# A change to a kernel

A Trainium2 kernel in raw Bass. Each change is traced through the code before it is run; then its result is given, and at the end why.

## The kernel

This version passes the check below. Parts that the changes do not touch are left out, as marked.

~~~python
from contextlib import ExitStack
import concourse.bass as bass
from concourse import mybir
P = 128
TQ = 4
QE = TQ * P
GQ = 4
GP = GQ // 2
CT = 4
CN = CT * P
HEADS = 8
RJ = 8
PARTS = 3
# ... lines 14 to 20 left out
I32 = mybir.dt.int32
# ... lines 22 to 28 left out
def wait(eng, sem, value):
    if isinstance(value, int) and value <= 0:
        return
    if isinstance(sem, Signal):
        eng.wait_ge(sem.sem, value + sem.base)
    else:
        eng.wait_ge(sem, value)
# ... lines 36 to 39 left out
        self.sem, self.base = sem, base
class Steps:
    def __init__(self, eng, sem, pin):
        self.eng, self.sem, self.n, self.pin = eng, sem, 0, pin
    def did(self, ins):
        ins.then_inc(self.sem, 1)
        self.n += 1
    def settle(self):
        self.eng.wait_ge(self.sem, self.n)
def gnn_kernel(nc, N, E, dims, a):
    F = dims["F"]
    NT, QT, ET = node_tiles(N), q_tiles(N), edge_tiles(E)
    NP, NPQ, EP = NT * P, QT * P, ET * P
    NQ, NG = ET // TQ, ET // TQ // GQ
    NC = -(-NT // CT)
    QC = -(-QT // CT)
    RP = ET // RJ
    D = F // HEADS
    F1 = F + 1
    KV, PAIR = 2 * F, 2 * F
    SC = F + HEADS
    AGG = SC + 1
    ACC = NP + QE
    assert RP <= P and F % 32 == 0 and AGG <= P
# ... lines 64 to 70 stand in the diff
        left = N - min(N, (c + 1) * CN)
        return -(-(E - left) // QE) - 1
    TAIL = ready(0) // GQ
# ... lines 74 to 77 left out
    with ctx:
        def sb(name, shape, dt=F32):
            return ctx.enter_context(nc.sbuf_tensor(name, shape, dt))
        def sem(name):
            return ctx.enter_context(nc.semaphore(name))
        def sems(name, n):
# ... lines 84 to 90 stand in the diff
        h_table = dram("h_table", (NP, F))
        rank_rows = dram("rank_rows", (NQ, QE), BF16)
        keep_rows = dram("keep_rows", (NQ, QE), BF16)
        deg_row = dram("deg_row", (NT, P))
        ident = sb("ident", [P, P])
# ... lines 96 to 101 left out
        src_lo = sb("src_lo", [P, ET])
        src_hi = sb("src_hi", [P, ET])
# ... lines 104 to 107 left out
        part_max = sb("part_max", [P, 2])
# ... lines 109 to 123 stand in the diff
        w2_t = sb("w2_t", [F, F1])
        ib_t = sb("ib_t", [F, F1])
        row_one = sb("row_one", [F, F1])
        center = sb("center", [F, F])
        w3_c = sb("w3_c", [F, F])
# ... lines 129 to 134 left out
        bn_par = sb("bn_par", [F, 4])
        gamma = sb("gamma", [F1, F])
        beta = sb("beta", [P, F])
# ... lines 138 to 140 left out
        msg = sb("msg", [P, 2, TQ, AGG])
# ... lines 142 to 163 left out
        at = 0
# ... lines 165 to 168 left out
        attr = carve(GQ * QE)[0:F1].rearrange("f (k e) -> f k e", k=GQ)
# ... lines 170 to 172 left out
        at = 0
        keep_row = carve(GQ * QE // 2)[0:F].bitcast(BF16).rearrange("f (k e) -> f k e", k=GQ)
        scanned = carve(2 * QE)[0:F].rearrange("f (k e) -> f k e", k=2)
# ... lines 176 to 179 left out
        weight_col = src_hi
        x_cols = acc_max[0:F1, 0:NPQ]
# ... lines 182 to 192 stand in the diff
        keep_b = prep[2][0:RP, W // 2:W].bitcast(BF16)
# ... lines 194 to 200 stand in the diff
        gathered = acc_max[:, 4 * F + 2 * P:4 * F + 2 * P + 2 * CT * F].rearrange("p (b t f) -> p b t f", b=2, t=CT)
        bank = [ctx.enter_context(nc.psum_tensor(f"bank{n}", [P, 512], F32)) for n in range(8)]
# ... lines 203 to 205 left out
        beta_row = bank[7][:, 256:256 + F]
        def quad(b, w):
            return b[:, 0:TQ * w].rearrange("p (j f) -> p j f", j=TQ)
# ... lines 209 to 211 left out
        iota_over_hi = bank[7][:, 0:NT].rearrange("p (o e) -> p o e", o=1).to_broadcast([P, TQ, NT])
        made, made_col = sem("made"), sem("made_col")
        ready_v, ready_p = sem("ready_v"), sem("ready_p")
# ... lines 215 to 224 stand in the diff
        idx_in = sems("idx_in", GP)
        rows_in = sems("rows_in", GQ)
        attr_in, rank_in, keep_in = sems("attr_in", GP), sems("rank_in", GP), sems("keep_in", GP)
# ... lines 228 to 254 left out
        c_mm, c_leak, c_act, c_scale, c_table, c_outs = sem("c_mm"), sem("c_leak"), sem("c_act"), sem("c_scale"), sem("c_table"), sems("c_outs", 2)
        u_x, u_turned, u_cols, u_mm, u_done = (sem(f"u_{n}") for n in ("x", "turned", "cols", "mm", "done"))
# ... lines 257 to 263 stand in the diff
                if loop:
                    with eng.Fori(lo, hi) as i:
                        body(i, kind)
                else:
# ... lines 268 to 273 stand in the diff
        def side_tile(q, kind):
            return kind and (not isinstance(q, int) or q < NT)
        def static(q):
            return isinstance(q, int)
# ... lines 278 to 282 left out
        def load_idx(sp, g, h):
            sp.dma_start(src_idx[:, 2 * h:2 * h + 2, :], a["src_cols"][bass.ds(g * 2, 2)].rearrange("q p t -> p q t")).then_inc(idx_in[h], 16)
        def next_idx(sp, s, i, h):
            for k in (2 * h, 2 * h + 1):
                wait(sp, rows_in[k], s.rows + (i + 1) * 16 * TQ)
            sp.sem_inc(pin_sp, 1)
# ... lines 289 to 298 stand in the diff
                sp.dma_start(q_win[:, k, j, :], q_table[bass.ds(first[j], P), :]).then_inc(win_in[k], 16)
# ... lines 300 to 313 left out
        def _(sp):
# ... lines 315 to 372 stand in the diff
                for h in range(GP):
# ... lines 374 to 389 stand in the diff
            wait(sp, deg_copied, 1)
# ... lines 391 to 448 left out
        def _(pool):
            pool.memset(ident[:], 0.0).then_inc(made, 1)
            pool.wait_ge(made, 1)
            pool.affine_select(out=ident[:], in_=ident[:], compare_op=ALU.not_equal, fill=1.0, base=0,
                               pattern=[[-1, P]], channel_multiplier=1).then_inc(made, 1)
            pool.iota(iota_s[:], [[1, P]], base=0, channel_multiplier=0, allow_small_or_imprecise_dtypes=True).then_inc(made_col, 1)
# ... lines 455 to 466 stand in the diff
                wait(pool, relu_outs[b], 16 * len(range(b, NC, 2)))
# ... lines 468 to 471 left out
            for b in range(2):
                wait(pool, d_outs[b], 16 * len(range(b, NC, 2)))
# ... lines 474 to 482 stand in the diff
                pe.wait_ge(ready_v, 2 if c == 0 else 3)
                if c == 4:
# ... lines 485 to 510 stand in the diff
                return at
            def window(out, nrow, at, left, right):
                for j in range(TQ):
                    here = bass.ds(at[j], P) if j else slice(0, P)
                    mm = pe.matmul(out[0:nrow, here], left(j), right(j), start=(j == 0), stop=(j == TQ - 1), skip_group_check=True)
                return mm
            s0 = passes[0]
            def factors(q, i, k, js):
                if 0 in js:
                    wait(pe, attr_in[k // 2], (i + 1) * 16)
                    wait(pe, msg_done, q - 1)
# ... lines 522 to 528 stand in the diff
                if TQ - 1 in js:
                    mm.then_inc(q_done, 1)
            def aggregate0(q, k):
                at = offsets(q)
# ... lines 533 to 535 left out
                window(bank[4], AGG, at, lambda j: msg[:, k % 2, j, :], lambda j: same[:, k % 2, j, :]).then_inc(s0.agg_done.sem, 1)
            same0_ready = s0.same_done
# ... lines 538 to 543 stand in the diff
            def turn_x(c):
                wait(pe, a_x, c + 1)
                wait(pe, a_relu, c)
                for m, t in enumerate(tiles_of(c)):
                    tr = pe.transpose(bank[6][0:F, m * P:(m + 1) * P], x_nodes[:, t, :], ident[:])
                tr.then_inc(a_turned_x, 1)
# ... lines 550 to 560 stand in the diff
                    q = i * GQ + k
                    if not (static(q) and q == 0):
# ... lines 563 to 573 left out
                    if more:
# ... lines 575 to 581 stand in the diff
                    turn_sums(c)
# ... lines 583 to 594 left out
            def back(q, k):
                wait(pe, scan_done, q + 1)
                wait(pe, peak_done, q)
                if static(q):
# ... lines 599 to 605 stand in the diff
                wait(pe, s1.same_done, q + 1)
                wait(pe, s1.copied, q)
                window(bank[2], F, at, lambda j: rows[:, k, j, 0:F], lambda j: same[:, k % 2, j, :]).then_inc(s1.agg_done.sem, 1)
            def count(q, k):
                wait(pe, hot_done, q + 1)
                for j in range(TQ):
                    mm = pe.matmul(hist, hot_lo[:, k % 2, j, :], hot_hi[:, k % 2, j, :], start=(static(q) and q == 0 and j == 0),
# ... lines 613 to 620 left out
            def norm_parts(c):
                here = slice(c * CN, c * CN + len(tiles_of(c)) * P)
                n = len(tiles_of(c)) * P
# ... lines 624 to 632 stand in the diff
                    q = i * GQ + k
                    behind = not (static(q) and q == 0)
# ... lines 635 to 710 left out
            for c in ripe(NQ, 1):
                wait(pe, s3.copied, ready(c) + 1)
# ... lines 713 to 748 stand in the diff
                act.sem_inc(pin_act, 1)
                act.mul(part[0:nrow, k % 2:k % 2 + 1], dst[0:nrow, bass.ds(first, 1)], cont[0:nrow, bass.ds(q, 1)]).then_inc(counts(held), 1)
# ... lines 751 to 755 left out
                act.activation(dst[0:nrow, bass.ds(first, 1)], src[0:nrow, 0:1], ACT.Identity,
                               bias=part[0:nrow, k % 2:k % 2 + 1]).then_inc(counts(copied), 1)
# ... lines 758 to 765 stand in the diff
# ... lines 766 to 793 left out
            def first_pass(i, kind):
                for k in range(GQ):
# ... lines 796 to 799 left out
                    act.activation(msg[:, k % 2, :, F:SC], score[:], ACT.Exp).then_inc(exp_done, 1)
                    if not (static(q) and q == 0):
# ... lines 802 to 808 stand in the diff
# ... lines 809 to 918 left out
        def _(dve):
# ... lines 920 to 931 stand in the diff
                dve.tensor_tensor(rank_b.rearrange("p (j e) -> p j e", j=RJ), by_tile, by_tile[:, :, 0:1].to_broadcast([RP, RJ, P]),
                                  ALU.subtract).then_inc(ranked, 1)
                dve.tensor_tensor(keep_b, edge_i, prev_i, ALU.is_equal).then_inc(ranked, 1)
            def edge_columns():
                dve.wait_ge(s_cols, 48)
                st.did(dve.tensor_tensor(rank_last[:], rank_col[:].bitcast(I32), rank_last[:].bitcast(I32), ALU.not_equal))
                st.settle()
                st.did(dve.tensor_tensor(rank_col[:], rank_col[:].bitcast(I32), first_b, ALU.subtract))
                st.settle()
                st.did(dve.scalar_tensor_tensor(out=rank_last[:], in0=rank_col[:], scalar=1.0, in1=rank_last[:], op0=ALU.add, op1=ALU.mult))
                st.settle()
                st.did(dve.tensor_scalar(rank_last[:], rank_last[:], -1.0, None, ALU.add))
                dve.wait_ge(s_first, 16)
                dve.wait_ge(s_quads, 32)
                by_quad = starts[:].rearrange("o (q t) -> o q t", t=TQ)
                dve.tensor_tensor(offs[:].rearrange("o (q t) -> o q t", t=TQ), by_quad, by_quad[:, :, 0:1].to_broadcast([1, NQ, TQ]),
                                  ALU.subtract).then_inc(offs_done, 1)
                dve.tensor_tensor(cont[:], quad_i[:, 0, :], quad_i[:, 1, :], ALU.is_equal).then_inc(offs_done, 1)
# ... lines 950 to 956 stand in the diff
                dve.memset(ws2_t[:, F:F1], 0.0)
# ... lines 958 to 993 stand in the diff
# ... lines 994 to 1007 left out
            def norm_of(c, root, r, s):
# ... lines 1009 to 1012 left out
                if s is not None:
                    st.did(dve.scalar_tensor_tensor(out=s, in0=moments[:, c % 2, 0:n, 0], scalar=-1.0, in1=r, op0=ALU.mult, op1=ALU.mult))
                    st.settle()
            def nodes1(c):
# ... lines 1017 to 1022 stand in the diff
                st.settle()
                st.did(dve.reciprocal(z_inv[:, 0:n, :], z_inv[:, 0:n, :]))
# ... lines 1025 to 1038 left out
            def first_pass(i, kind):
                for k in range(GQ):
# ... lines 1041 to 1058 left out
                    dve.tensor_tensor(heads(msg[:, k % 2, :, 0:F]), heads(rows[:, k, :, F:KV]),
# ... lines 1060 to 1073 stand in the diff
                for c in ripe(slot, 1):
# ... lines 1075 to 1170 left out
            def nodes4(c):
# ... lines 1172 to 1174 left out
                for m, t in enumerate(tiles):
                    b = (bank[0], bank[1], bank[5], bank[6])[2 * (c % 2) + m // 2][:, (m % 2) * 2 * F:(m % 2 + 1) * 2 * F]
                    ins = dve.scalar_tensor_tensor(out=xu[:, t, :], in0=b, scalar=c_in[:, t:t + 1], in1=xu[:, t, :], op0=ALU.mult, op1=ALU.add)
# ... lines 1178 to 1209 left out
            def sum5(c):
# ... lines 1211 to 1213 left out
                for m, t in enumerate(tiles):
                    ins = dve.scalar_tensor_tensor(out=h_new[:, c % 2, m, :], in0=centred(c)[m][:, F:2 * F], scalar=r_all[:, t:t + 1],
# ... lines 1216 to 1256 left out
            dve.wait_ge(s_weight, 16)
# ... lines 1258 to 1267 stand in the diff
    src, dst = np.asarray(inputs["src"]), np.asarray(inputs["dst"])
    attr, weight = np.asarray(inputs["edge_attr_96"]), np.asarray(inputs["edge_weight"])
# ... lines 1270 to 1278 left out
    before = np.full((et * P,), -1, dst.dtype)
    before[1:] = dp[:-1]
    after = np.full((et * P,), -1, dst.dtype)
    after[:-1] = dp[1:]
    tiles = dp.reshape(et, P)
    return n, e, f, {
# ... lines 1285 to 1291 left out
        "quad_first": np.ascontiguousarray(tiles[::TQ, 0]).reshape(1, et // TQ),
        "quad_before": np.ascontiguousarray(before.reshape(et, P)[::TQ, 0]).reshape(1, et // TQ),
# ... lines 1294 to 1300 stand in the diff
    from concourse.bass_utils import run_bass_kernel_spmd as _run
# ... lines 1302 to 1310 left out
~~~

## The check

Each version is built for the chip and then run in the instruction-level simulator with its race detector on. The run must end, and the outputs must be finite and agree with the reference within bounds. A version can fail by a data race, a semaphore race, a deadlock, NaN or inf, wrong values, a read of memory that it has not written, or a refusal by the build. The simulator fills memory that was never written with NaN and refuses most reads of bytes that still belong to an earlier tile. The race detector takes semaphore waits and drains, with what follows from them, as order. Queue order serves between TensorE's matmuls and transposes, except in the row-tile case below; on another engine it does not order a compute instruction's write after an earlier compute instruction's read, whatever the distance. It also counts as data races, when nothing orders them, two engines on one PSUM bank and 32-partition quadrant, reads included; two matmuls from different row tiles of one tiling mode into one bank and quadrant; and two Pool instructions in which different Q7 cores both read or both write the same 16 partitions, the cores being counted from each operand's start partition. A wait on an engine's compute instruction covers its earlier compute instructions. Most reads of SBUF or PSUM bytes last written under another tensor's name are refused, padding included.

## Change 1, to the kernel above

~~~diff
--- before.py
+++ after.py
@@ -64,7 +64,7 @@
     def tiles_of(c, n=NT):
         return range(c * CT, min(n, (c + 1) * CT))
     def upper(c):
-        return sum(len(tiles_of(m, QT)) > 2 for m in range(c + 1))
+        return sum(len(tiles_of(m)) > 2 for m in range(c + 1))
     def valid(c):
         return min(N, (c + 1) * CN) - c * CN
     def ready(c):
@@ -84,7 +84,7 @@
             return [sem(f"{name}{m}") for m in range(n)]
         def dram(name, shape, dt=F32):
             return nc.dram_tensor(name, shape, dt, kind="Internal").ap()
-        kv_table = dram("kv_table", (NPQ, KV))
+        kv_table = dram("kv_table", (NP, KV))
         q_table = dram("q_table", (NPQ, PARTS * F), BF16)
         pair_table = dram("pair_table", (NP, PAIR))
         ci_table = dram("ci_table", (NP, F))
@@ -109,15 +109,10 @@
         acc = sb("acc", [P, ACC])
         acc_max = sb("acc_max", [P, ACC])
         spare = sb("spare", [P, 2 * NP])
-        w_qkv = sb("w_qkv", [F1, 3 * F])
-        w_e = sb("w_e", [F1, F])
-        w_pool = sb("w_pool", [F1, F])
-        w_s1 = sb("w_s1", [F, F])
-        w_s2 = sb("w_s2", [F, F])
-        w_n1 = sb("w_n1", [F, F])
-        w_n2 = sb("w_n2", [F, F])
-        w_2 = sb("w_2", [F1, F])
-        w_3 = sb("w_3", [F, F])
+        weights = sb("weights", [F1, 11 * F])
+        w_q, w_e, w_pool, w_2 = (weights[:, m * F:(m + 1) * F] for m in (2, 3, 4, 5))
+        w_kv = weights[:, 0:2 * F]
+        w_s1, w_s2, w_n1, w_n2, w_3 = (weights[0:F, m * F:(m + 1) * F] for m in range(6, 11))
         ws1_t = sb("ws1_t", [F, F1])
         ws2_t = sb("ws2_t", [F, F1])
         wn1_t = sb("wn1_t", [F, F])
@@ -182,11 +177,15 @@
         x_turn = spare[0:F1, 0:NP]
         r_wide = spare[0:F, NP:2 * NP]
         xu = spare[:, 0:NT * 2 * F].rearrange("p (t w) -> p t w", t=NT)
-        q_all = spare[:, 0:QC * CT * PARTS * F // 2].bitcast(BF16).rearrange("p (c t w) -> p c t w", c=QC, t=CT)
-        at = QC * CT * PARTS * F // 2
+        at = NP
         W = RJ * P
         prep = [spare[:, at + m * W:at + (m + 1) * W] for m in range(3)]
         assert at + 3 * W + ET + 2 * NQ <= 2 * NP
+        QB = 4
+        q_words = CT * PARTS * F // 2
+        assert QB * q_words + 2 * CT * F <= 3 * W
+        q_all = spare[:, at:at + QB * q_words].bitcast(BF16).rearrange("p (b t w) -> p b t w", b=QB, t=CT)
+        q_full = spare[:, at + QB * q_words:at + QB * q_words + 2 * CT * F].rearrange("p (b t w) -> p b t w", b=2, t=CT)
         edge_i = prep[0][0:RP].bitcast(I32)
         prev_i = prep[1][0:RP].bitcast(I32)
         rank_b = prep[2][0:RP, 0:W // 2].bitcast(BF16)
@@ -194,7 +193,6 @@
         first_b = spare[:, at + 3 * W:at + 3 * W + ET].bitcast(I32)
         quad_i = spare[:, at + 3 * W + ET:at + 3 * W + ET + 2 * NQ].bitcast(I32).rearrange("p (m q) -> p m q", m=2)
         kv_out = acc[:, 0:3 * CT * KV].rearrange("p (b t w) -> p b t w", b=3, t=CT)
-        q_full = acc[:, 3 * CT * KV:3 * CT * KV + 2 * CT * F].rearrange("p (b t w) -> p b t w", b=2, t=CT)
         x_two = acc_max[:, 0:2 * F].rearrange("p (k f) -> p k f", k=2)
         x_two_t = acc_max[0:F1, 2 * F:2 * F + 2 * P].rearrange("f (k e) -> f k e", k=2)
         x_plus = acc_max[:, 2 * F + 2 * P:4 * F + 2 * P].rearrange("p (k f) -> p k f", k=2)
@@ -215,10 +213,11 @@
         pin_act, pin_dve, pin_sp, pin_pool = sem("pin_act"), sem("pin_dve"), sem("pin_sp"), sem("pin_pool")
         seq = sem("seq")
         x_in = sems("x_in", 5)
-        s_qkv, s_edges, s_first, s_cols, s_src, s_quads = (sem(f"s_{n}") for n in ("qkv", "edges", "first", "cols", "src", "quads"))
-        s_weights, s_nodes, s_weight = sem("s_weights"), sem("s_nodes"), sem("s_weight")
+        s_kv, s_edges, s_first, s_cols, s_src, s_quads = (sem(f"s_{n}") for n in ("kv", "edges", "first", "cols", "src", "quads"))
+        s_weights, s_rows, s_nodes, s_weight = sem("s_weights"), sem("s_rows"), sem("s_nodes"), sem("s_weight")
         kv_mm, kv_act, kv_dve, kv_outs = sem("kv_mm"), sem("kv_act"), sem("kv_dve"), sems("kv_outs", 3)
-        q_mm, q_scaled, q_rest, q_mid, q_split, q_out = (sem(f"q_{n}") for n in ("mm", "scaled", "rest", "mid", "split", "out"))
+        q_mm, q_scaled, q_rest, q_mid, q_split = (sem(f"q_{n}") for n in ("mm", "scaled", "rest", "mid", "split"))
+        q_outs = sems("q_outs", QB)
         ranked, rows_out, prep_done = sem("ranked"), sem("rows_out"), sem("prep_done")
         offs_done = sem("offs_done")
         turned_w, copied_w, prod_w, rhs_done = (sem(n) for n in ("turned_w", "copied_w", "prod_w", "rhs_done"))
@@ -257,7 +256,11 @@
         d_mm, d_sum, d_scale, d_table, d_outs = sem("d_mm"), sem("d_sum"), sem("d_scale"), sem("d_table"), sems("d_outs", 2)
         v_plus, v_done, ones_row = sem("v_plus"), sem("v_done"), sem("ones_row")
         e_mm, e_sum, e_scale, e_table, e_outs = sem("e_mm"), sem("e_sum"), sem("e_scale"), sem("e_table"), sems("e_outs", 2)
-        W_LOADS = 8 + 3 + 4 + 4
+        QUERIES = 6
+        PREP = 16
+        assert QC - QUERIES + 2 <= PREP - 4 and PREP % GQ == 0
+        def query(q):
+            return q + QUERIES if isinstance(q, int) and q + QUERIES < QC else None
         block = ctx.enter_context(nc.Block())
         def rolled(eng, body, parts):
             for lo, hi, loop, kind in parts:
@@ -268,6 +271,7 @@
                     for i in range(lo, hi):
                         body(i, kind)
         PLAIN = [(0, 1, False, True), (1, TAIL, True, True), (TAIL, NG, False, True)]
+        FIRST = [(0, PREP // GQ, False, True), (PREP // GQ, TAIL, True, True), (TAIL, NG, False, True)]
         SIDE = NT // GQ
         WITH_SIDE = [(0, 1, False, True), (1, SIDE, True, True), (SIDE, SIDE + 1, False, True),
                      (SIDE + 1, TAIL, True, False), (TAIL, NG, False, False)]
@@ -289,10 +293,19 @@
             load_idx(sp, h if static(i) and i == NG - 1 else i * GP + GP + h, h)
         def load_attr(sp, g, h):
             sp.dma_start(attr[0:F, 2 * h:2 * h + 2, :], a["attr_cols"][:, bass.ds(g * (2 * QE), 2 * QE)]).then_inc(attr_in[h], 16)
+        def load_rank(sp, g, h):
             sp.dma_start(rank_row[:, 2 * h:2 * h + 2, :], pair_row(rank_rows, g).to_broadcast([P, 2 * QE])).then_inc(rank_in[h], 16)
         def load_keep(sp, g, h):
             sp.dma_start(keep_row[:, 2 * h:2 * h + 2, :], pair_row(keep_rows, g).to_broadcast([F, 2 * QE])).then_inc(keep_in[h], 16)
+        def store_query(sp, c):
+            n = len(tiles_of(c, QT))
+            wait(sp, q_split, c + 1)
+            sp.dma_start(q_table.rearrange("(t p) w -> p t w", p=P)[:, c * CT:c * CT + n, :],
+                         q_all[:, c % QB, 0:n, :]).then_inc(q_outs[c % QB], 16)
         def load_windows(sp, q, k):
+            if static(q):
+                c = min(q, QC - 1)
+                wait(sp, q_outs[c % QB], (c // QB + 1) * 16)
             _, first = nc.values_load_multi_w_load_instructions(starts[0:1, bass.ds(q * TQ, TQ)], engines=[sp.engine],
                                                                 min_val=0, max_val=NPQ - P)
             for j in range(TQ):
@@ -315,58 +328,49 @@
             edges = (0, CN, 4 * CN, 7 * CN, 10 * CN, NPQ)
             def load_x(m):
                 sp.dma_start(x_cols[0:F, edges[m]:edges[m + 1]], a["x_cols"][:, edges[m]:edges[m + 1]]).then_inc(x_in[m], 16)
-            load_x(0)
-            for m, (w, b) in enumerate((("L0_gnn_Wq", "L0_gnn_bq"), ("L0_gnn_Wk", "L0_gnn_bk"),
-                                        ("L0_gnn_Wv", "L0_gnn_bv"))):
-                sp.dma_start(w_qkv[0:F, m * F:(m + 1) * F], a[w]).then_inc(s_qkv, 16)
-                sp.dma_start(w_qkv[F:F1, m * F:(m + 1) * F], a[b].rearrange("(o f) -> o f", o=1)).then_inc(s_qkv, 16)
-            for m in range(1, 5):
+            sp.dma_start(w_kv, a["weights"][:, 0:2 * F]).then_inc(s_kv, 16)
+            for m in range(5):
                 load_x(m)
             sp.dma_start(edge_i, a["dst_tiles"].rearrange("(p j) e -> p (j e)", j=RJ)).then_inc(s_edges, 16)
             sp.dma_start(prev_i, a["dst_before"].rearrange("(p j) e -> p (j e)", j=RJ)).then_inc(s_edges, 16)
             sp.dma_start(starts[:], a["tile_first"]).then_inc(s_first, 16)
+            sp.dma_start(weights[:, 2 * F:11 * F], a["weights"][:, 2 * F:11 * F]).then_inc(s_weights, 16)
             sp.dma_start(first_b, a["tile_first"].to_broadcast([P, ET])).then_inc(s_cols, 16)
             sp.dma_start(rank_col[:].bitcast(I32), a["dst_cols"]).then_inc(s_cols, 16)
             sp.dma_start(rank_last[:].bitcast(I32), a["dst_next"]).then_inc(s_cols, 16)
             sp.dma_start(quad_i[:, 0, :], a["quad_first"].to_broadcast([P, NQ])).then_inc(s_quads, 16)
             sp.dma_start(quad_i[:, 1, :], a["quad_before"].to_broadcast([P, NQ])).then_inc(s_quads, 16)
-            for c in range(QC):
+            sp.dma_start(beta[:], a["L3_gnn_beta"].rearrange("(o f) -> o f", o=1).to_broadcast([P, F])).then_inc(s_rows, 16)
+            load_idx(sp, 0, 0)
+            load_idx(sp, 1, 1)
+            for c in range(NC):
                 wait(sp, kv_act, c + 1)
                 wait(sp, kv_dve, upper(c))
-                n = len(tiles_of(c, QT))
+                n = len(tiles_of(c))
                 sp.dma_start(kv_table.rearrange("(t p) w -> p t w", p=P)[:, c * CT:c * CT + n, :],
                              kv_out[:, c % 3, 0:n, :]).then_inc(kv_outs[c % 3], 16)
-            load_idx(sp, 0, 0)
-            load_idx(sp, 1, 1)
-            wait(sp, ranked, 2)
-            sp.dma_start(rank_rows.rearrange("(p r) e -> p (r e)", p=RP), rank_b).then_inc(rows_out, 16)
-            sp.dma_start(keep_rows.rearrange("(p r) e -> p (r e)", p=RP), keep_b).then_inc(rows_out, 16)
-            for c in range(QC):
-                wait(sp, q_split, c + 1)
-                n = len(tiles_of(c, QT))
-                sp.dma_start(q_table.rearrange("(t p) w -> p t w", p=P)[:, c * CT:c * CT + n, :],
-                             q_all[:, c, 0:n, :]).then_inc(q_out, 16)
-            sp.dma_start(src_lo[:].bitcast(I32).rearrange("p (g t) -> p g t", t=TQ), a["src_cols"].rearrange("g p t -> p g t")).then_inc(s_src, 16)
-            for t, w, b in ((w_e, "L0_gnn_We", "L0_gnn_be"), (w_pool, "L1_gnn_W_pool", "L1_gnn_b_pool"),
-                            (w_2, "L2_gnn_weight", "L2_gnn_bias"), (w_s1, "L1_gnn_W_self1", None),
-                            (w_s2, "L1_gnn_W_self2", None), (w_n1, "L1_gnn_W_neigh1", None),
-                            (w_n2, "L1_gnn_W_neigh2", None), (w_3, "L3_gnn_W", None)):
-                sp.dma_start(t[0:F, :], a[w]).then_inc(s_weights, 16)
-                if b:
-                    sp.dma_start(t[F:F1, :], a[b].rearrange("(o f) -> o f", o=1)).then_inc(s_weights, 16)
-            for m, v in enumerate(("L1_gnn_g1", "L1_gnn_g2", "L1_gnn_beta1", "L1_gnn_beta2")):
-                sp.dma_start(bn_par[:, m:m + 1], a[v].rearrange("(f o) -> f o", o=1)).then_inc(s_weights, 16)
-            sp.dma_start(ib_t[:, F:F1], a["L3_gnn_bias"].rearrange("(f o) -> f o", o=1)).then_inc(s_weights, 16)
-            sp.dma_start(gamma[:], a["L3_gnn_gamma"].rearrange("(o f) -> o f", o=1).to_broadcast([F1, F])).then_inc(s_weights, 16)
-            sp.dma_start(beta[:], a["L3_gnn_beta"].rearrange("(o f) -> o f", o=1).to_broadcast([P, F])).then_inc(s_weights, 16)
-            sp.dma_start(rhs_u[F:F1, 0:F], a["L2_gnn_bias"].rearrange("(o f) -> o f", o=1)).then_inc(s_weights, 16)
+                if c == 5:
+                    wait(sp, ranked, 2)
+                    sp.dma_start(rank_rows.rearrange("(p r) e -> p (r e)", p=RP), rank_b).then_inc(rows_out, 16)
+                    sp.dma_start(keep_rows.rearrange("(p r) e -> p (r e)", p=RP), keep_b).then_inc(rows_out, 16)
+                if c == 8:
+                    wait(sp, ready_v, 5)
+                    for h in range(GP):
+                        load_attr(sp, h, h)
             sp.wait_ge(s_first, 16)
             sp.wait_ge(rows_out, 32)
-            sp.wait_ge(q_out, 16 * QC)
             for h in range(GP):
-                load_attr(sp, h, h)
-                for k in (2 * h, 2 * h + 1):
-                    load_windows(sp, k, k)
+                load_rank(sp, h, h)
+            for q in range(GQ):
+                store_query(sp, q)
+                load_windows(sp, q, q)
+            for c in range(GQ, QUERIES):
+                store_query(sp, c)
+            sp.dma_start(src_lo[:].bitcast(I32).rearrange("p (g t) -> p g t", t=TQ), a["src_cols"].rearrange("g p t -> p g t")).then_inc(s_src, 16)
+            sp.dma_start(bn_par[:], a["columns"]).then_inc(s_rows, 16)
+            sp.dma_start(ib_t[:, F:F1], a["L3_gnn_bias"].rearrange("(f o) -> f o", o=1)).then_inc(s_rows, 16)
+            sp.dma_start(gamma[:], a["L3_gnn_gamma"].rearrange("(o f) -> o f", o=1).to_broadcast([F1, F])).then_inc(s_rows, 16)
+            sp.dma_start(rhs_u[F:F1, 0:F], a["L2_gnn_bias"].rearrange("(o f) -> o f", o=1)).then_inc(s_rows, 16)
             sp.dma_start(x_nodes[:], a["x_nodes"]).then_inc(s_nodes, 16)
             s = passes[0]
             def first_pass(i, kind):
@@ -374,16 +378,21 @@
                     g = i * GP + h
                     next_idx(sp, s, i, h)
                     if not (static(i) and i == NG - 1):
+                        for k in (2 * h, 2 * h + 1):
+                            c = query(i * GQ + k if static(i) else i)
+                            if c is not None:
+                                store_query(sp, c)
                         wait(sp, q_done, g * 2 + 2)
                         sp.sem_inc(pin_sp, 1)
                         load_attr(sp, g + GP, h)
+                        load_rank(sp, g + GP, h)
                         for k in (2 * h, 2 * h + 1):
                             load_windows(sp, i * GQ + GQ + k, k)
                     if static(i):
                         for slot in (2 * g, 2 * g + 1):
                             for c in ripe(slot, 2):
                                 store_pair(sp, c)
-            rolled(sp, first_pass, PLAIN)
+            rolled(sp, first_pass, FIRST)
             for slot in (NQ, NQ + 1):
                 for c in ripe(slot, 2):
                     store_pair(sp, c)
@@ -455,12 +464,12 @@
             pool.iota(iota_col[:], [[0, 1]], base=0, channel_multiplier=1, allow_small_or_imprecise_dtypes=True).then_inc(made_col, 1)
             pool.wait_ge(made_col, 2)
             for n, (tile, value) in enumerate(((x_cols[F:F1, 4 * CN:NPQ], 1.0), (row_one[:], 0.0), (row_one[:, F:F1], 1.0),
-                                               (msg[:, :, :, SC:AGG], 1.0), (acc[:, 3 * CT * KV + 2 * CT * F:ACC], 0.0))):
+                                               (msg[:, :, :, SC:AGG], 1.0), (acc[:, 3 * CT * KV:ACC], 0.0), (x_turn[F:F1, :], 1.0))):
                 wait(pool, ready_p, n)
                 pool.memset(tile, value).then_inc(ready_p, 1)
-            pool.wait_ge(ready_p, 5)
+            pool.wait_ge(ready_p, 6)
             for b in range(3):
-                wait(pool, kv_outs[b], 16 * len(range(b, QC, 3)))
+                wait(pool, kv_outs[b], 16 * len(range(b, NC, 3)))
             edge_pass_pool(pool, passes[0], kv_table, KV, msg_done)
             for b in range(2):
                 wait(pool, x_outs[b], 16 * len(range(b, NC, 2)))
@@ -474,9 +483,8 @@
             edge_pass_pool(pool, passes[3], h_table, F, passes[3].agg_done)
         @block.tensor
         def _(pe):
-            pe.wait_ge(s_qkv, 16 * 6)
-            for c in range(QC):
-                mine = list(tiles_of(c, QT))
+            pe.wait_ge(s_kv, 16)
+            for c in range(NC):
                 for m, lo in enumerate((0, 1, 4, 7, 10)):
                     if c == lo:
                         pe.wait_ge(x_in[m], 16)
@@ -485,26 +493,33 @@
                     pe.wait_ge(ready_p, 1)
                 wait(pe, kv_act, c - 1)
                 wait(pe, kv_dve, upper(c - 2))
-                for m, t in enumerate(mine):
+                for m, t in enumerate(tiles_of(c)):
                     mm = pe.matmul(bank[2 * (c % 2) + m // 2][:, (m % 2) * KV:(m % 2 + 1) * KV], x_cols[:, t * P:(t + 1) * P],
-                                   w_qkv[:, F:3 * F], start=True, stop=True)
+                                   w_kv, start=True, stop=True)
                 mm.then_inc(kv_mm, 1)
+            pe.wait_ge(s_weights, 16)
+            def queries(c):
                 wait(pe, q_scaled, c - 1)
-                for m, t in enumerate(mine):
-                    mm = pe.matmul(bank[4 + c % 2][:, m * F:(m + 1) * F], x_cols[:, t * P:(t + 1) * P], w_qkv[:, 0:F], start=True, stop=True)
+                for m, t in enumerate(tiles_of(c, QT)):
+                    mm = pe.matmul(bank[5 + c % 2][:, m * F:(m + 1) * F], x_cols[:, t * P:(t + 1) * P], w_q, start=True, stop=True)
                 mm.then_inc(q_mm, 1)
-            pe.wait_ge(s_weights, 16 * W_LOADS)
-            pe.wait_ge(made, 2)
-            pe.wait_ge(prep_done, 1)
-            pe.wait_ge(kv_act, QC)
-            pe.wait_ge(kv_dve, upper(QC - 1))
-            for m, w in enumerate((w_s1, w_s2, w_n1)):
-                pe.transpose(bank[6][0:F, m * F:(m + 1) * F], w[:], ident[0:F, 0:F])
-            pe.transpose(bank[6][0:F, 3 * F:3 * F + F1], w_2[:], ident[0:F1, 0:F1])
-            pe.matmul(bank[3][0:F, 0:F], center[:], w_3[:], start=True, stop=True).then_inc(turned_w, 1)
-            pe.wait_ge(copied_w, 1)
-            pe.matmul(bank[6][0:F1, 0:F], w2_t[:], w3_c[:], start=True, stop=True)
-            pe.matmul(bank[6][0:F1, F:2 * F], ib_t[:], center[:], start=True, stop=True).then_inc(prod_w, 1)
+            for c in range(QUERIES):
+                queries(c)
+            pe.wait_ge(kv_act, NC)
+            pe.wait_ge(kv_dve, upper(NC - 1))
+            def turn_weights():
+                pe.wait_ge(made, 2)
+                pe.wait_ge(prep_done, 1)
+                pe.wait_ge(s_rows, 16 * 5)
+                pe.wait_ge(q_scaled, QC)
+                for m, w in enumerate((w_s1, w_s2, w_n1)):
+                    pe.transpose(bank[6][0:F, m * F:(m + 1) * F], w, ident[0:F, 0:F])
+                pe.transpose(bank[6][0:F, 3 * F:3 * F + F1], w_2, ident[0:F1, 0:F1])
+                pe.matmul(bank[5][0:F, 0:F], center[:], w_3, start=True, stop=True).then_inc(turned_w, 1)
+            def fold_weights():
+                pe.wait_ge(copied_w, 1)
+                pe.matmul(bank[6][0:F1, 0:F], w2_t[:], w3_c[:], start=True, stop=True)
+                pe.matmul(bank[6][0:F1, F:2 * F], ib_t[:], center[:], start=True, stop=True).then_inc(prod_w, 1)
             def offsets(q):
                 _, at = nc.values_load_multi_w_load_instructions(offs[0:1, bass.ds(q * TQ, TQ)], engines=[pe.engine],
                                                                  min_val=0, max_val=QE - P)
@@ -522,7 +537,7 @@
                     wait(pe, pick_done, q + 1)
                     wait(pe, win_in[k], (i + 1) * 16 * TQ)
                 for j in js:
-                    pe.matmul(quad(bank[k % 2], F)[:, j, :], attr[:, k, j * P:(j + 1) * P], w_e[:], start=True, stop=True)
+                    pe.matmul(quad(bank[k % 2], F)[:, j, :], attr[:, k, j * P:(j + 1) * P], w_e, start=True, stop=True)
                     for m in range(PARTS):
                         mm = pe.matmul(quad(bank[2 + k % 2], F)[:, j, :], pick[:, k % 2, j * P:(j + 1) * P],
                                        q_win[:, k, j, m * F:(m + 1) * F], start=(m == 0), stop=(m == PARTS - 1))
@@ -538,6 +553,7 @@
             def turn_sums(c):
                 wait(pe, s0.copied, ready(c) + 1)
                 wait(pe, a_sum, c)
+                pe.wait_ge(rhs_done, 1)
                 for m, t in enumerate(tiles_of(c)):
                     tr = pe.transpose(bank[5][:, m * AGG:(m + 1) * AGG], acc[0:AGG, t * P:(t + 1) * P], ident[0:AGG, 0:AGG])
                 tr.then_inc(a_turned, 1)
@@ -550,11 +566,10 @@
             def pool_x(c):
                 wait(pe, a_cols, c + 1)
                 for m, t in enumerate(tiles_of(c)):
-                    mm = pe.matmul(bank[6][:, m * F:(m + 1) * F], x_turn[:, t * P:(t + 1) * P], w_pool[:], start=True, stop=True)
+                    mm = pe.matmul(bank[6][:, m * F:(m + 1) * F], x_turn[:, t * P:(t + 1) * P], w_pool, start=True, stop=True)
                 mm.then_inc(a_pool, 1)
             pe.wait_ge(offs_done, 2)
-            pe.wait_ge(rhs_done, 1)
-            pe.wait_ge(ready_v, 5)
+            pe.wait_ge(ready_v, 6)
             factors(0, 0, 0, range(TQ))
             def first_pass(i, kind):
                 for k in range(GQ):
@@ -575,7 +590,13 @@
                         factors(*ahead, range(2, TQ))
                     for c in late:
                         pool_x(c)
-            rolled(pe, first_pass, PLAIN)
+                    if query(q) is not None:
+                        queries(query(q))
+                    if static(q) and q == QC - QUERIES:
+                        turn_weights()
+                    if static(q) and q == QC - QUERIES + 1:
+                        fold_weights()
+            rolled(pe, first_pass, FIRST)
             aggregate0(NQ - 1, GQ - 1)
             for slot in (NQ, NQ + 1):
                 for c in ripe(slot, 1):
@@ -599,7 +620,7 @@
                     for c in ripe(q, 2):
                         wait(pe, b_stat, c + 1)
                 for j in range(TQ):
-                    mm = pe.matmul(quad(bank[3], F)[:, j, :], scanned[:, k % 2, j * P:(j + 1) * P], w_n2[:], start=True, stop=True)
+                    mm = pe.matmul(quad(bank[3], F)[:, j, :], scanned[:, k % 2, j * P:(j + 1) * P], w_n2, start=True, stop=True)
                 mm.then_inc(back_done, 1)
             def sums(q, k):
                 at = offsets(q)
@@ -624,9 +645,9 @@
                 wait(pe, b_mean, c + 1)
                 wait(pe, max_copied, ready(c) + 1)
                 wait(pe, b_stat, c)
-                pe.matmul(bank[5][0:F, 0:n], w_s1[:], x_turn[0:F, here], start=True, stop=False)
-                pe.matmul(bank[5][0:F, 0:n], w_n1[:], acc[0:F, here], start=False, stop=True)
-                pe.matmul(bank[3][0:F, 0:n], w_s2[:], x_turn[0:F, here], start=True, stop=False)
+                pe.matmul(bank[5][0:F, 0:n], w_s1, x_turn[0:F, here], start=True, stop=False)
+                pe.matmul(bank[5][0:F, 0:n], w_n1, acc[0:F, here], start=False, stop=True)
+                pe.matmul(bank[3][0:F, 0:n], w_s2, x_turn[0:F, here], start=True, stop=False)
                 pe.matmul(bank[3][0:F, 0:n], ident[0:F, 0:F], acc_max[0:F, here], start=False, stop=True).then_inc(b_mm, 1)
             def second_pass(i, kind):
                 for k in range(GQ):
@@ -713,36 +734,42 @@
                 products(c, F1, rhs_5, e_sum, e_mm)
         @block.scalar
         def _(act):
-            def mid(c):
+            for c in range(NC):
+                n = min(2, len(tiles_of(c)))
+                wait(act, kv_mm, c + 1)
+                wait(act, kv_outs[c % 3], c // 3 * 16)
+                act.copy(kv_out[:, c % 3, 0:n, :], bank[2 * (c % 2)][:, 0:n * KV].rearrange("p (t w) -> p t w", t=n)).then_inc(kv_act, 1)
+            def queries(c):
+                n = len(tiles_of(c, QT))
+                wait(act, q_mm, c + 1)
+                wait(act, q_split, c - 1)
+                wait(act, q_outs[c % QB], c // QB * 16)
+                src = bank[5 + c % 2][:, 0:n * F].rearrange("p (t w) -> p t w", t=n)
+                act.mul(q_full[:, c % 2, 0:n, :], src, float(D) ** -0.5)
+                act.mul(q_all[:, c % QB, 0:n, 0:F], src, float(D) ** -0.5).then_inc(q_scaled, 1)
+            def middles(c):
                 n = len(tiles_of(c, QT))
                 wait(act, q_rest, c + 1)
-                act.copy(q_all[:, c, 0:n, F:2 * F], q_full[:, c % 2, 0:n, :]).then_inc(q_mid, 1)
-            for c in range(QC):
-                n = len(tiles_of(c, QT))
-                wait(act, kv_mm, c + 1)
-                wait(act, kv_outs[c % 3], c // 3 * 16)
-                act.copy(kv_out[:, c % 3, 0:2, :], bank[2 * (c % 2)][:, 0:2 * KV].rearrange("p (t w) -> p t w", t=2)).then_inc(kv_act, 1)
-                wait(act, q_mm, c + 1)
-                wait(act, q_split, c - 1)
-                src = bank[4 + c % 2][:, 0:n * F].rearrange("p (t w) -> p t w", t=n)
-                act.mul(q_full[:, c % 2, 0:n, :], src, float(D) ** -0.5)
-                act.mul(q_all[:, c, 0:n, 0:F], src, float(D) ** -0.5).then_inc(q_scaled, 1)
+                act.copy(q_all[:, c % QB, 0:n, F:2 * F], q_full[:, c % 2, 0:n, :]).then_inc(q_mid, 1)
+            act.wait_ge(rows_out, 32)
+            for c in range(QUERIES):
+                queries(c)
                 if c > 0:
-                    mid(c - 1)
-            mid(QC - 1)
-            act.wait_ge(turned_w, 1)
-            act.copy(ws1_t[:, 0:F], bank[6][0:F, 0:F])
-            act.copy(ws2_t[:, 0:F], bank[6][0:F, F:2 * F])
-            act.copy(wn1_t[:], bank[6][0:F, 2 * F:3 * F])
-            act.copy(w2_t[:], bank[6][0:F, 3 * F:3 * F + F1])
-            act.copy(rhs_u[0:F, F:2 * F], bank[3][0:F, 0:F])
-            act.copy(beta_row, beta[:])
-            act.copy(w3_c[:], bank[3][0:F, 0:F]).then_inc(copied_w, 1)
-            act.wait_ge(prod_w, 1)
-            act.copy(rhs_4[:, F:2 * F], bank[6][0:F, 0:F])
-            act.copy(rhs_4[:, 0:F], w_2[0:F, :])
-            act.copy(rhs_u[F:F1, F:2 * F], bank[6][F:F1, 0:F])
-            act.copy(rhs_5[:, 0:F], bank[6][0:F1, F:2 * F]).then_inc(rhs_done, 1)
+                    middles(c - 1)
+            def copy_weights():
+                act.wait_ge(turned_w, 1)
+                act.copy(ws1_t[:, 0:F], bank[6][0:F, 0:F])
+                act.copy(ws2_t[:, 0:F], bank[6][0:F, F:2 * F])
+                act.copy(wn1_t[:], bank[6][0:F, 2 * F:3 * F])
+                act.copy(w2_t[:], bank[6][0:F, 3 * F:3 * F + F1])
+                act.copy(rhs_u[0:F, F:2 * F], bank[5][0:F, 0:F])
+                act.copy(w3_c[:], bank[5][0:F, 0:F]).then_inc(copied_w, 1)
+            def copy_folded():
+                act.wait_ge(prod_w, 1)
+                act.copy(rhs_4[:, F:2 * F], bank[6][0:F, 0:F])
+                act.copy(rhs_4[:, 0:F], w_2[0:F, :])
+                act.copy(rhs_u[F:F1, F:2 * F], bank[6][F:F1, 0:F])
+                act.copy(rhs_5[:, 0:F], bank[6][0:F1, F:2 * F]).then_inc(rhs_done, 1)
             def spread(q, k, dst, nrow, src, part, summed, held, copied):
                 first = act.value_load(starts[0:1, bass.ds(q * TQ, 1)], min_val=0, max_val=N)
                 wait(act, copied, q)
@@ -758,8 +785,8 @@
             s0 = passes[0]
             act.wait_ge(s_first, 16)
             act.wait_ge(offs_done, 2)
-            act.wait_ge(ready_p, 5)
-            act.wait_ge(ready_v, 5)
+            act.wait_ge(ready_p, 6)
+            act.wait_ge(ready_v, 6)
             def spread0(q, k):
                 spread(q, k, acc, AGG, bank[4], part_sum, s0.agg_done, s0.held, s0.copied)
             def root(c, var, done, of=None, out=None):
@@ -802,7 +829,15 @@
                         spread0(q - 1, (k - 1) % GQ)
                     if static(q):
                         nodes1(q)
-            rolled(act, first_pass, PLAIN)
+                        if q < QC - QUERIES + 1:
+                            middles(q + QUERIES - 1)
+                        if query(q) is not None:
+                            queries(query(q))
+                        if q == QC - QUERIES:
+                            copy_weights()
+                        if q == QC - QUERIES + 1:
+                            copy_folded()
+            rolled(act, first_pass, FIRST)
             spread0(NQ - 1, GQ - 1)
             for slot in (NQ, NQ + 1):
                 nodes1(slot)
@@ -920,12 +955,15 @@
             dve.memset(eps[:], LN_EPS).then_inc(ready_v, 1)
             dve.memset(x_cols[F:F1, 0:CN], 1.0).then_inc(ready_v, 1)
             dve.memset(x_cols[F:F1, CN:4 * CN], 1.0).then_inc(ready_v, 1)
-            dve.memset(attr[F:F1, :, :], 1.0).then_inc(ready_v, 1)
             st = Steps(dve, seq, pin_dve)
+            def rest(c):
+                n = len(tiles_of(c, QT))
+                wait(dve, q_scaled, c + 1)
+                dve.tensor_tensor(q_full[:, c % 2, 0:n, :], q_full[:, c % 2, 0:n, :], q_all[:, c % QB, 0:n, 0:F], ALU.subtract).then_inc(q_rest, 1)
             def split(c):
                 n = len(tiles_of(c, QT))
                 wait(dve, q_mid, c + 1)
-                dve.tensor_tensor(q_all[:, c, 0:n, 2 * F:3 * F], q_full[:, c % 2, 0:n, :], q_all[:, c, 0:n, F:2 * F], ALU.subtract).then_inc(q_split, 1)
+                dve.tensor_tensor(q_all[:, c % QB, 0:n, 2 * F:3 * F], q_full[:, c % 2, 0:n, :], q_all[:, c % QB, 0:n, F:2 * F], ALU.subtract).then_inc(q_split, 1)
             def edge_rows():
                 dve.wait_ge(s_edges, 32)
                 by_tile = edge_i.rearrange("p (j e) -> p j e", j=RJ)
@@ -950,7 +988,9 @@
             def constants():
                 dve.wait_ge(made, 2)
                 dve.wait_ge(made_col, 2)
+                dve.wait_ge(s_rows, 16)
                 dve.tensor_copy(iota, iota_s[:])
+                dve.tensor_copy(beta_row, beta[:])
                 dve.tensor_copy(ib_t[:, 0:F], ident[0:F, 0:F])
                 dve.tensor_copy(rhs_u[0:F, 0:F], ident[0:F, 0:F])
                 dve.memset(ws1_t[:, F:F1], 0.0)
@@ -958,36 +998,45 @@
                 st.did(dve.tensor_scalar(center[:], ident[0:F, 0:F], -1.0 / F, None, ALU.add))
                 st.settle()
                 dve.sem_inc(prep_done, 1)
-            for c in range(QC):
-                n = len(tiles_of(c, QT))
-                wait(dve, kv_mm, c + 1)
-                wait(dve, kv_outs[c % 3], c // 3 * 16)
+            for c in range(NC):
+                n = len(tiles_of(c))
                 if n > 2:
+                    wait(dve, kv_mm, c + 1)
+                    wait(dve, kv_outs[c % 3], c // 3 * 16)
                     dve.tensor_copy(kv_out[:, c % 3, 2:n, :], bank[2 * (c % 2) + 1][:, 0:(n - 2) * KV].rearrange("p (t w) -> p t w", t=n - 2)).then_inc(kv_dve, 1)
-                wait(dve, q_scaled, c + 1)
-                dve.tensor_tensor(q_full[:, c % 2, 0:n, :], q_full[:, c % 2, 0:n, :], q_all[:, c, 0:n, 0:F], ALU.subtract).then_inc(q_rest, 1)
+                if c == 0:
+                    dve.memset(attr[F:F1, 0:2, :], 1.0).then_inc(ready_v, 1)
+                if c == 1:
+                    dve.memset(attr[F:F1, 2:4, :], 1.0).then_inc(ready_v, 1)
+                if c == 3:
+                    edge_rows()
+                if c == 6:
+                    constants()
+                if c == 8:
+                    edge_columns()
+            dve.wait_ge(kv_act, NC)
+            dve.memset(bank[2][:, TQ * F:QE], 0.0)
+            dve.memset(bank[4][:], 0.0).then_inc(ready_v, 1)
+            for c in range(QUERIES):
+                rest(c)
                 if c > 0:
                     split(c - 1)
-                if c == 3:
-                    edge_rows()
-                if c == 5:
-                    constants()
-                if c == 7:
-                    edge_columns()
-            split(QC - 1)
-            dve.memset(bank[2][:, TQ * F:QE], 0.0)
-            dve.memset(bank[4][:], 0.0).then_inc(ready_v, 1)
-            dve.wait_ge(s_src, 16)
-            st.did(dve.tensor_scalar(src_hi[:].bitcast(I32), src_lo[:].bitcast(I32), P.bit_length() - 1, None, ALU.arith_shift_right))
-            st.settle()
-            st.did(dve.tensor_scalar(src_lo[:].bitcast(I32), src_lo[:].bitcast(I32), P - 1, None, ALU.bitwise_and))
-            st.settle()
-            for part in (src_lo, src_hi):
-                st.did(dve.tensor_copy(part[:], part[:].bitcast(I32)))
-            st.settle()
-            dve.wait_ge(rhs_done, 1)
-            st.did(dve.tensor_tensor(rhs_5[:, F:2 * F], rhs_5[:, 0:F], gamma[:], ALU.mult))
-            st.settle()
+            def sources(step):
+                if step == 0:
+                    dve.wait_ge(s_src, 16)
+                    st.did(dve.tensor_scalar(src_hi[:].bitcast(I32), src_lo[:].bitcast(I32), P.bit_length() - 1, None, ALU.arith_shift_right))
+                    st.settle()
+                if step == 1:
+                    st.did(dve.tensor_scalar(src_lo[:].bitcast(I32), src_lo[:].bitcast(I32), P - 1, None, ALU.bitwise_and))
+                    st.settle()
+                if step == 2:
+                    dve.tensor_copy(src_lo[:], src_lo[:].bitcast(I32))
+                    st.did(dve.tensor_copy(src_hi[:], src_hi[:].bitcast(I32)))
+                    st.settle()
+                if step == 3:
+                    dve.wait_ge(rhs_done, 1)
+                    st.did(dve.tensor_tensor(rhs_5[:, F:2 * F], rhs_5[:, 0:F], gamma[:], ALU.mult))
+                    st.settle()
             def one_hot(out, base, values, q, n):
                 return dve.tensor_tensor(out, base, over(values[:, bass.ds(q * TQ, TQ)], n), ALU.is_equal)
             s0 = passes[0]
@@ -1017,6 +1066,8 @@
                 n = len(tiles_of(c))
                 here = slice(c * CT, c * CT + n)
                 turned = bank[5][:, 0:n * AGG].rearrange("p (t w) -> p t w", t=n)
+                if c == 0:
+                    dve.wait_ge(s_nodes, 16)
                 wait(dve, a_turned, c + 1)
                 st.did(dve.tensor_scalar(z_inv[:, 0:n, :], turned[:, :, F:SC], 1e-6, None, ALU.add))
                 dve.tensor_copy(deg_in[:, here], turned[:, :, SC])
@@ -1060,14 +1111,16 @@
                                       weight_of[k % 2].rearrange("p j (h o) -> p j h o", o=1).to_broadcast([P, TQ, HEADS, D]),
                                       ALU.mult).then_inc(msg_done, 1)
                     if static(q):
-                        if q < GQ:
-                            wait(dve, q_out, 16 * QC)
-                            dve.memset(x_turn[F:F1, q * NP // GQ:(q + 1) * NP // GQ], 1.0)
+                        if q < QC - QUERIES + 1:
+                            split(q + QUERIES - 1)
+                        if query(q) is not None:
+                            rest(query(q))
+                        if PREP - 4 <= q < PREP:
+                            sources(q - PREP + 4)
                         for c in ripe(q, 1):
                             nodes1(c)
-            dve.wait_ge(s_nodes, 16)
             picks(0, 0, 0)
-            rolled(dve, first_pass, PLAIN)
+            rolled(dve, first_pass, FIRST)
             for slot in (NQ, NQ + 1):
                 for c in ripe(slot, 2):
                     scale1(c)
@@ -1258,10 +1311,11 @@
             rolled(dve, fourth_pass, WITH_SIDE)
             for slot in (NQ, NQ + 1, NQ + 2):
                 nodes5_at(slot)
-_WEIGHTS = ['L0_gnn_Wq', 'L0_gnn_bq', 'L0_gnn_Wk', 'L0_gnn_bk', 'L0_gnn_We', 'L0_gnn_be', 'L0_gnn_Wv', 'L0_gnn_bv',
-            'L1_gnn_W_self1', 'L1_gnn_W_neigh1', 'L1_gnn_W_pool', 'L1_gnn_b_pool', 'L1_gnn_W_self2',
-            'L1_gnn_W_neigh2', 'L1_gnn_g1', 'L1_gnn_beta1', 'L1_gnn_g2', 'L1_gnn_beta2', 'L2_gnn_weight',
-            'L2_gnn_bias', 'L3_gnn_W', 'L3_gnn_bias', 'L3_gnn_gamma', 'L3_gnn_beta']
+_MATRICES = [('L0_gnn_Wk', 'L0_gnn_bk'), ('L0_gnn_Wv', 'L0_gnn_bv'), ('L0_gnn_Wq', 'L0_gnn_bq'), ('L0_gnn_We', 'L0_gnn_be'),
+             ('L1_gnn_W_pool', 'L1_gnn_b_pool'), ('L2_gnn_weight', 'L2_gnn_bias'), ('L1_gnn_W_self1', None),
+             ('L1_gnn_W_self2', None), ('L1_gnn_W_neigh1', None), ('L1_gnn_W_neigh2', None), ('L3_gnn_W', None)]
+_COLUMNS = ['L1_gnn_g1', 'L1_gnn_g2', 'L1_gnn_beta1', 'L1_gnn_beta2']
+_ROWS = ['L2_gnn_bias', 'L3_gnn_bias', 'L3_gnn_gamma', 'L3_gnn_beta']
 def laid_out(inputs):
     import numpy as np
     x = np.asarray(inputs["x"])
@@ -1294,7 +1348,10 @@
         "src_cols": np.ascontiguousarray(padded(src, et * P, n).reshape(et // TQ, TQ, P).transpose(0, 2, 1)),
         "weight_cols": np.ascontiguousarray(padded(weight, et * P, 0).reshape(et, P).T),
         "attr_cols": np.ascontiguousarray(padded(attr, et * P, 0).T),
-        **{name: np.ascontiguousarray(inputs[name]) for name in _WEIGHTS},
+        "weights": np.concatenate([np.concatenate([np.asarray(inputs[w]), np.asarray(inputs[b])[None] if b else np.zeros((1, f), x.dtype)])
+                                   for w, b in _MATRICES], axis=1),
+        "columns": np.stack([np.asarray(inputs[name]) for name in _COLUMNS], axis=1),
+        **{name: np.ascontiguousarray(inputs[name]) for name in _ROWS},
     }
 def kernel(**inputs):
     import concourse.bacc as _bacc
~~~

### Trace

1. The diff in order.
- `upper` and `kv_table` move from QT/NPQ to NT/NP.
- Nine weight tensors become one `weights` [F1, 11F] with slices.
- `q_all` becomes a ring of QB=4 at `spare[NP:]`, over `prep`; `q_full` moves there from `acc`.
- `s_qkv` and `q_out` go; `s_kv`, `s_rows` and four `q_outs` come. QUERIES=6, PREP=16, `query`, and `FIRST` with 16 static slots.
- SP: packed loads, `load_rank` split off, `store_query`, and a wait in `load_windows`.
- Pool: the `acc` memset starts at 3·CT·KV; the ones row of `x_turn` becomes a sixth memset.
- PE: key/value loop over NC, queries in banks 5 and 6, weight folding inside the first pass, w_3 product in bank 5.
- ACT and DVE: matching splits; `beta_row` written by DVE; `sources` in slots 12 to 15.
- Host: `weights`, `columns`, `_ROWS`.

2. Sizes. F is a multiple of 32 with F+9 ≤ 128, so at most 96. At F=96 q_words is 4·3·96/2 = 576. The ring takes 2304 words and `q_full` 768, together 3072 = 3W, so the assert holds exactly. `first_b` starts at `at + 3 * W` and `quad_i` after it, both outside the ring. `weights` has the same 11F columns as before, so space does not grow there.

3. Host order. `_MATRICES` is k, v, q, e, pool, L2, self1, self2, neigh1, neigh2, L3. The slices are w_kv 0:2F, then (2,3,4,5) for q, e, pool, 2 and 6 to 10 for s1, s2, n1, n2, 3. They match. `_COLUMNS` is g1, g2, beta1, beta2, the old `bn_par` order.

4. Does the ring overwrite `prep` while it is read? ACT does `act.wait_ge(rows_out, 32)` before `queries(0)`. The two row stores follow `wait(sp, ranked, 2)`, and DVE's `ranked` increments are on the last readers of `edge_i` and `prev_i`. The DMA reads of `rank_b` and `keep_b` have then ended. Closed.

5. Key/value phase. For c=0 PE fills banks 0 and 1, c=1 banks 2 and 3, c=2 waits `kv_act` 1 and `upper(0)`. Now a last chunk may hold one tile: ACT uses `n = min(2, ...)`, DVE skips at n ≤ 2, and `upper` counts by the same test. The `kv_out` ring has three slots, guarded by `c // 3 * 16`; Pool waits all NC stores. Are rows past NP gathered? Source padding is n, and the same indices gather from `h_table` and `pair_table` of NP rows, while the NT tiles store every row of NP.

6. `ready_v`: eps 1, x_cols 2 and 3, attr halves 4 and 5, bank 4 memset 6. SP asks 5 at c=8, DVE gives it at c=1. PE and ACT ask 6. DVE waits `kv_act` NC before clearing banks 2 and 4, so no ACT read of bank 2 remains. `ready_p` reaches 6 by Pool's six memsets. SP's wait for `ranked` at c=5 needs DVE at c=3, which needs only store 0. No cycle.

7. `s_rows` is shared by five DMAs, and DVE waits for 16 in `constants`. Could another DMA supply those counts? The other four are issued after `store_query(0)`, which waits `q_split` 1; DVE's `split(0)` follows `constants` in its program. So only beta can have counted. PE waits the full 80 before folding; `gamma` is read after `rhs_done`, which descends from it.

8. Query chain, c=2. PE waits `q_scaled` 1. ACT waits `q_split` 1, so split(0) has read `q_full[0]`, and split(0) itself waited for middles(0). For c=4 ACT waits `q_outs[0]` 16, the store of chunk 0. `rest` waits `q_scaled`, `middles` waits `q_rest`, `split` waits `q_mid`: each read after write, and each same-engine write after read, passes through another engine's semaphore.

9. Does the prologue deadlock? SP's `store_query(5)` waits `q_split` 6, but split(5) is run by DVE at q=0. Slot 0 needs attr, rank, windows 0 and 1 and the gather indices; all are issued earlier on SP. ACT's middles(5) comes after its slot 0 exponentials. `s_nodes` was moved into `nodes1`, so DVE does not wait for the later `x_nodes` load. It moves.

10. Middle trip, i=0, h=0: stores 6 and 7, the latter after split(7) at DVE q=2. Slots 2 and 3 have windows and attr already. Then windows 4, 5 load. At h=1 stores 8, 9 need split(9) at q=4, whose windows 4 and 5 are loaded. ACT `queries(10)` at q=4 needs store 6, done. At i=2 store 15 (if it exists) needs q=10, with windows 10 and 11 loaded at i=1, h=1. The chain keeps ahead.

11. Windows against stores. Window q waits chunk q. With the premise of `ready`, that each node has an edge, a tile j begins at node ≤ 512q+128j, and its window ends by 512q+511, inside chunk q. Semaphore ambiguity: window 4 asks `q_outs[0]` 32 while chunk 8 is stored only at h=1. Chunk c+4 cannot be stored before c completed, since ACT waited. Closed.

12. Folding. The last `queries(QC-1)` is at q=QC-7. At QC-6 PE waits `q_scaled` QC, so ACT has finished with banks 5 and 6. PE has issued the preceding aggregate by then, which lets ACT reach `copy_weights`. `fold_weights` waits `copied_w`, and ACT's last copy covers its earlier reads. `turn_sums` waits `rhs_done` before reusing bank 5; x turns need DVE results that follow. `sources(3)` at q=15 waits `rhs_done`, produced at QC-5 ≤ 11.

13. `acc` and `x_turn`. Columns below 2304 hold finite key/value data, as `kv_out`; the rest are zeroed by Pool, and ACT waits `ready_p` 6 before spreading. The spread follows gathers that follow every `kv_outs`, so the store DMAs have read `acc`. The ones row of `x_turn` lies in `spare[0:NP]`, no longer under `q_all`. DVE writes `beta_row` in bank 7 beside `iota`, with a settle after.

14. `x_cols` in `acc_max` is now read by PE until q=QC-7. The writer of its alias `x_two` sits in left-out lines; nothing printed writes it in these early slots. PE's wait for `x_in[4]` happens only if NC > 10. The old loop ran to QC; with NC=10 and QC=11 a wait would be missing. The values of N are not printed, so this stays a small risk.

15. `sources`: step 0 settles before step 1 rewrites `src_lo`, step 1 before step 2, and the counted copy of `src_hi` covers that of `src_lo`. Their use is in the later count pass.

16. Weighing: no certain fault was found. The riskiest access is the four-deep `q_all` ring over `prep`, closed by `wait(act, q_outs[c % QB], c // QB * 16)` and `act.wait_ge(rows_out, 32)`. The remaining doubt is the `x_in[4]` wait and hidden users of `acc_max`. Forecast: the version passes.

Verdict before the run: it passes the check (chance of passing: 79 in 100).

### Result

The version passed the check. It also gave the right result on a Trainium2 chip.

## Why change 1 passed

A near version deadlocked:

~~~text
DeadlockException: Deadlock detected!
simulate(): machine quiescent with 8 timeline(s) still parked — deadlock:
  Core 0: SP waits for an instruction of its own.
  The program has branches, so an instruction said to be still to come may never run.
  Core 0: SP is stuck at I-382 (TensorLoad, kernel.py:309): q_outs0 (Sem135) is 16 and must be >= 32. SP I-498 (DMACopy, kernel.py:303) would add 16, but comes 36 instructions after this wait, on the same engine; 1 more instruction would add to it.
[cut]
~~~

From that version to this one:

~~~diff
--- before.py
+++ after.py
@@ -85,5 +85,5 @@
         def dram(name, shape, dt=F32):
             return nc.dram_tensor(name, shape, dt, kind="Internal").ap()
-        kv_table = dram("kv_table", (NPQ, KV))
+        kv_table = dram("kv_table", (NP, KV))
         q_table = dram("q_table", (NPQ, PARTS * F), BF16)
         pair_table = dram("pair_table", (NP, PAIR))
@@ -365,4 +365,6 @@
                 store_query(sp, q)
                 load_windows(sp, q, q)
+            for c in range(GQ, QUERIES):
+                store_query(sp, c)
             sp.dma_start(src_lo[:].bitcast(I32).rearrange("p (g t) -> p g t", t=TQ), a["src_cols"].rearrange("g p t -> p g t")).then_inc(s_src, 16)
             sp.dma_start(bn_par[:], a["columns"]).then_inc(s_rows, 16)
~~~

The easiest place to break was the hand-over between stored query chunks and window loads. `load_windows` waits `q_outs[c % QB]` for `(c // QB + 1) * 16`, so window 4 needs `q_outs[0]` at 32, which takes the stores of chunks 0 and 4. The main pass starts storing at `q + QUERIES`, chunk 6, and the first prologue loop stores 0 to 3. Chunks 4 and 5 come only from `for c in range(GQ, QUERIES): store_query(sp, c)`.

The near version lacked that loop. Its message fits: SP stood with `q_outs0` at 16 needing 32, which `load_windows` asks only for chunk 4, so at window 4 in trip i=0, h=0. The DMACopy I-498, on the same engine and after the wait, is likely chunk 8's store in h=1; the one further adder is likely chunk 12. SP thus waited for its own later instruction. The `kv_table` hunk has no part in this.

In the passing version SP waits in the prologue for `split(5)`, which DVE runs at q=0. Slot 0 needs only loads already issued, so this wait is met. The rule, that SP cannot reach a store behind its own blocked wait, comes from the code and the message.

The trace in hindsight. Steps 9 to 11 decided it: 9 showed that the prologue's `store_query(5)` can finish, 11 that "window 4 asks `q_outs[0]` 32". They never say that the loop over `range(GQ, QUERIES)` alone supplies chunk 4, and step 16 names the ring reuse instead, so the deciding guard was closed only in passing.



Step 14's two doubts, the `x_in[4]` wait and unseen users of `acc_max`, are settled by the pass for these inputs; two adders left after the stuck wait suggest chunks 8 and 12, so QC of at least 13. Step 12's "x turns need DVE results that follow" and step 13's spread order rest partly on left-out lines.

To carry over. When a preloaded store loop is split between a prologue and a steady loop on one queue, list the index each part stores and check that every chunk that a window load waits for is stored earlier on that queue, with no index skipped between the parts.
